# A change to a kernel

A Trainium2 kernel in raw Bass. Each change is traced through the code before it is run; then its result is given, and at the end why.

## The inputs

The reference program's inputs, by name, type and shape:

~~~text
x: float32 [16, 128, 128]
ctx_1024: float32 [16, 128, 128]
g_xattn: float32 [2]
g_ffn: float32 [2]
L0_xattn_w_q: float32 [128, 128]
L0_xattn_b_q: float32 [128]
L0_xattn_w_k: float32 [128, 128]
L0_xattn_b_k: float32 [128]
L0_xattn_w_v: float32 [128, 128]
L0_xattn_b_v: float32 [128]
L0_xattn_w_o: float32 [128, 128]
L0_xattn_b_o: float32 [128]
L0_ffn_gate_w: float32 [128, 64]
L0_ffn_shared_gate_w: float32 [128, 1]
L0_ffn_shared_gate_up_w: float32 [128, 512]
L0_ffn_shared_down_w: float32 [256, 128]
L0_ffn_expert_gate_up_w: float32 [64, 128, 128]
L0_ffn_expert_down_w: float32 [64, 64, 128]
L1_xattn_Wq: float32 [128, 128]
L1_xattn_bq: float32 [128]
L1_xattn_Wk: float32 [128, 128]
L1_xattn_bk: float32 [128]
L1_xattn_Wv: float32 [128, 128]
L1_xattn_bv: float32 [128]
L1_xattn_Wo: float32 [128, 128]
L1_xattn_bo: float32 [128]
L1_ffn_W: float32 [128, 128]
L1_ffn_b: float32 [128]
L1_ffn_V_r: float32 [128, 32]
L1_ffn_C: float32 [128, 32]
~~~

## The kernel

This version passes the check below. Parts that the changes do not touch are left out, as marked.

~~~python
from contextlib import ExitStack
import numpy as np
import concourse.bass as bass
from concourse import mybir
F32 = mybir.dt.float32
F16 = mybir.dt.float16
BF16 = mybir.dt.bfloat16
I32 = mybir.dt.int32
I16 = mybir.dt.int16
ALU = mybir.AluOpType
ACT = mybir.ActivationFunctionType
AXX = mybir.AxisListType.X
P = 128
NB = 16
D = 128
T = NB * P
HEADS, DH = 16, 8
G = 4
J = 4
SCALE = float(DH) ** -0.5
EXPERTS, TOPK, CAP = 64, 8, 64
# ... lines 22 to 24 left out
EG = 16
NG = EXPERTS // EG
DIG = 8
# ... lines 28 to 30 left out
C_ID, C_TRI, C_QUAD, C_OWN, C_DIG, C_TOK, C_TOK8 = 0, 128, 256, 260, 276, 284, 300
NCONST = 316
def shape_constants():
    c = np.zeros((P, NCONST), np.float32)
    p = np.arange(P)
    c[:, C_ID:C_ID + P] = np.eye(P)
    c[:, C_TRI:C_TRI + P] = p[:, None] < p[None, :]
    for j in range(J):
        c[:, C_QUAD + j] = p // 32 == j
    c[:, C_OWN:C_OWN + EG] = p[:, None] % EG == np.arange(EG)[None, :]
    c[:, C_DIG:C_DIG + DIG] = np.arange(DIG)
    c[:, C_TOK:C_TOK + NB] = p[:, None] + P * np.arange(NB)[None, :] + 1
    c[:, C_TOK8:C_TOK8 + NB] = TOPK * (p[:, None] + P * np.arange(NB)[None, :]) - TOPK * np.arange(NB)[None, :] - 1
    return c
def program(nc, x, ctx, consts, wqkvo, bcol, brow, gates, gate_w, sgu, sdown, egu, edown,
            ffn_wt, ffn_vt, ffn_ct, out):
    with ExitStack() as es:
        def sb(name, shape, dt=F32):
            return es.enter_context(nc.sbuf_tensor(name, shape, dt))
        def sem(name):
            return es.enter_context(nc.semaphore(name))
        bank = [es.enter_context(nc.psum_tensor(f"bank{i}", [P, 512], F32)) for i in range(8)]
        table = nc.dram_tensor("token_table", (T + 1, ROW), F32).ap()
        parts = nc.dram_tensor("expert_parts", (T * TOPK, D), F32).ap()
        X = sb("X", [P, NB, D])
        CON = sb("CON", [P, NCONST])
        W = sb("W", [P, 2, 4, D])
        BC = sb("BC", [P, 2, 3])
        WV = [W[:, layer, 2, :] for layer in range(2)]
        WV_slots = [bass.AP(v.tensor, v.offset + 16, [v.ap[0], [32, J], [-16, 2], [1, 16]]) for v in WV]
        NBO = 3 * D
        BIG = sb("BIG", [P, 8192])
        BR = BIG[:, 0:NBO]
        BR_rest = BIG[:, NBO:2 * NBO]
        BR_part = BIG[:, 2 * NBO:3 * NBO].bitcast(BF16).rearrange("p (k n) -> p k n", k=2)
        B3 = sb("B3", [P, NBO], BF16)
        GT = sb("GT", [P, 4])
        TH = sb("TH", [P, 4])
        ones_b = sb("ones_b", [P, P], BF16)
        negid_b = sb("negid_b", [P, P], BF16)
        tri_b = sb("tri_b", [P, P], BF16)
        off_b = sb("off_b", [P, P], BF16)
        ident = CON[:, C_ID:C_ID + P]
        CXB = sb("CXB", [P, 2, D])
        XN = sb("XN", [P, 2, D])
# ... lines 76 to 85 stand in the diff
        NM = sb("NM", [P, G, J], BF16)
        E = STORE_B[:, :].rearrange("p (g n) -> p g n", g=G)
        CT = sb("CT", [P, 4, 2, 32])
        CT_v = CT[:, :, :, :].rearrange("p b r w -> p b (r w)")[:, :, 16:48].rearrange("p b (s d) -> p b s d", d=DH)
        CT_den = bass.AP(CT_v.tensor, CT_v.offset - 16, [CT_v.ap[0], [64, 4], [48, 2], [1, 2]])
        RD = sb("RD", [P, 4, G, 1])
        CS = sb("CS", [P, 4, G, DH])
        CN = sb("CN", [P, 2, D])
        STATS = sb("STATS", [P, 2, 6])
        MV = sb("MV", [P, NB, 2])
        RS3 = sb("RS3", [P, NB, 1])
        RS = RS3[:, :, 0]
        VE = sb("VE", [P, NB])
        TB = sb("TB", [P, NB, D])
        WDT = sb("WDT", [P, NB, EXPERTS, 2])
        XNT = sb("XNT", [P, T])
        GW = sb("GW", [P, EXPERTS + 1])
        SGU = sb("SGU", [P, 2 * FS])
        SD = sb("SD", [P, 2, D])
        EGU = sb("EGU", [P, EXPERTS, 2 * FE])
        ED = sb("ED", [P, EXPERTS // 2, D])
        ROUTE = sb("ROUTE", [P, 4, NB, EXPERTS])
        LG = ROUTE[:, 0, :, :]
        STEP = sb("STEP", [P, NB, EXPERTS], BF16)
        MASK = sb("MASK", [P, NB, EXPERTS], BF16)
        POS = ROUTE[:, 1, :, :]
        SLOT3 = ROUTE[:, 3, :, :].rearrange("p n e -> p (n e)").bitcast(I16).rearrange("p (w n e) -> p w n e", w=2, n=NB)
        SLOT, HI = SLOT3[:, 0, :, :], SLOT3[:, 1, :, :]
        LOW = sb("LOW", [P, NB, EXPERTS], I16)
        TOP = sb("TOP", [P, NB, 8])
        SUMS3 = sb("SUMS3", [P, NB, 1])
        SUMS = SUMS3[:, :, 0]
        SG = sb("SG", [P, NB])
        HOT = BIG[:, :].bitcast(F16).rearrange("p (w n g s e) -> p w n g s e", w=2, n=NB, g=NG, s=DIG)
        GA = BIG[:, :].rearrange("p (c r) -> p c r", r=ROW)
        IDX = sb("IDX", [P, NG, DIG, EG])
        IDF = sb("IDF", [P, CH])
        IDI = sb("IDI", [P, CH], I32)
        OWNP = sb("OWNP", [P, DIG, 2, EG])
        WD = sb("WD", [P, CH, 2])
        DST = sb("DST", [P, CH], I32)
        XG = STORE_A[:, :].rearrange("p (b s n) -> p b s n", b=2, s=DIG)
        TG = sb("TG", [P, 512])
        H1 = sb("H1", [P, 512])
        AH = sb("AH", [P, EG // 2, 2, CAP])
        YT = sb("YT", [P, DIG, DIG, EG // 2, 2])
        YS = ROUTE[:, :, :, :].rearrange("p a n e -> p (a n e)").rearrange("p (c d) -> p c d", d=D)
        TS_ = STORE_B[:, 0:1024].rearrange("p (c n) -> p c n", c=2)
        HS = STORE_B[:, 1024:2048].rearrange("p (c n) -> p c n", c=2)
        SH = sb("SH", [P, 4, D])
        PART = YS[:, 0:4 * TOPK, :].rearrange("p (b k) d -> p b (k d)", b=4)
        HALF = H1[:, :]
        QUARTER = TG[:, 0:256]
        YSUM = sb("YSUM", [P, 2, D])
        STATS_T = sb("STATS_T", [P, 2, 6])
        MV_T = sb("MV_T", [P, 2, 2])
        VAR_T = sb("VAR_T", [P, 2, 1])
        RS_T = sb("RS_T", [P, 2, 1])
        minus_half = sb("minus_half", [P, NB])
        FIRST = sb("FIRST", [1, 1])
        NTOP = sb("NTOP", [P, NB])
        TOPX = sb("TOPX", [P, NB, TOPK])
        ZERO = PART[:, 0, :]
        WF = sb("WF", [P, D])
        FWT = sb("FWT", [P, D])
        FVC = sb("FVC", [32, 2, D])
        zrow = sb("zrow", [1, ROW])
        OT = EGU[:, 0:NB, :].rearrange("p (m n) d -> p m n d", m=4)
        ld_con, ld_w, ld_b, ld_moe, ld_ffn = (sem(n) for n in ("ld_con", "ld_w", "ld_b", "ld_moe", "ld_ffn"))
        ld_shared = sem("ld_shared")
        ld_x = [sem(f"ld_x{m}") for m in range(4)]
        ld_w0, sel_zero, vm_zero, sel_set = sem("ld_w0"), sem("sel_zero"), sem("vm_zero"), sem("sel_set")
        cx_in = [sem("cx_in0"), sem("cx_in1")]
        const_set, dve_set, bias_mm, bias_set = sem("const_set"), sem("dve_set"), sem("bias_mm"), sem("bias_set")
        gates_done = sem("gates_done")
# ... lines 161 to 168 stand in the diff
        ctx_turned, ctx_scaled = sem("ctx_turned"), sem("ctx_scaled")
        zero_set, zero_st = sem("zero_set"), sem("zero_st")
        e_var, e_rs, e_xn, e_tr, e_xt = (sem(n) for n in ("e_var", "e_rs", "e_xn", "e_tr", "e_xt"))
        m_lg, m_lgc, m_top, m_exp, m_step, m_mask, m_less = (
            sem(n) for n in ("m_lg", "m_lgc", "m_top", "m_exp", "m_step", "m_mask", "m_less"))
        step_set = sem("step_set")
        m_scan, m_low, m_high, m_numbered, m_slot = (
            sem(n) for n in ("m_scan", "m_low", "m_high", "m_numbered", "m_slot"))
        m_pos, m_hot, m_ids, m_idx = sem("m_pos"), sem("m_hot"), sem("m_ids"), sem("m_idx")
        m_tab, m_tabw = sem("m_tab"), sem("m_tabw")
        g_in = [sem(f"g_in{g}") for g in range(NG)]
        g_tr, g_xt, g_up, g_tanh, g_h1, g_act, g_dn, g_yt, g_bk, g_ys, g_wd, g_own = (
            sem(n) for n in ("g_tr", "g_xt", "g_up", "g_tanh", "g_h1", "g_act", "g_dn", "g_yt", "g_bk", "g_ys", "g_wd", "g_own"))
        y_st = sem("y_st")
        h_mm, h_tanh, h_h1, h_act, h_dn, h_sh, h_x = (sem(n) for n in ("h_mm", "h_tanh", "h_h1", "h_act", "h_dn", "h_sh", "h_x"))
        p_in = [sem(f"p_in{b}") for b in range(4)]
        p_first, p_step, p_sum, p_x, p_stat, p_aggr, p_var, p_rs = (
            sem(n) for n in ("p_first", "p_step", "p_sum", "p_x", "p_stat", "p_aggr", "p_var", "p_rs"))
        f_mm, f_x = sem("f_mm"), sem("f_x")
        f_st = sem("f_st")
        x_v = x.rearrange("(n p) d -> p n d", p=P)
        ctx_v = ctx.rearrange("(n p) d -> n p d", p=P)
        out_v = out.rearrange("(m n p) d -> m p n d", p=P, n=4)
        parts_z = parts.rearrange("(b a r) d -> b a (r d)", b=NB, a=P)
        egu_v = egu.rearrange("(b e) h f -> b h e f", b=NB)
        edown_v = edown.rearrange("(b k u) i h -> b (u i) k h", b=NB, u=2)
        parts_v = parts.rearrange("(n p k) d -> n p (k d)", p=P, k=TOPK)
        def wait(eng, semaphore, value):
            if isinstance(value, int) and value <= 0:
                return
            eng.wait_ge(semaphore, value)
        def over_batches(eng, layer, step, peeled=2):
            def pair(i, last):
                for p in range(2):
                    step(i, p, NB * layer + 2 * i + p, last)
            pair(0, False)
            with eng.Fori(1, NB // 2 - peeled) as i:
                pair(i, False)
            for i in range(NB // 2 - peeled, NB // 2):
                pair(i, i == NB // 2 - 1)
        def each_batch(layer, step):
            for b in range(NB):
                step(b // 2, b % 2, NB * layer + b, b == NB - 1)
        block = es.enter_context(nc.Block())
        @block.sync
# ... lines 214 to 270 left out
        def _(pool):
# ... lines 272 to 276 left out
            pool.memset(SEL[:, :, :, :, :], 0.0).then_inc(sel_zero, 1)
            pool.memset(VM[:, :, :, :], 0.0).then_inc(vm_zero, 1)
            pool.wait_ge(vm_zero, 1)
            for s in range(G):
# ... lines 281 to 319 left out
                pool.tensor_tensor(HALF[:, :], PART[:, p, 0:512], PART[:, p, 512:1024], ALU.add).then_inc(p_step, 1)
                pool.wait_ge(p_step, n * 2 - 3)
                pool.tensor_tensor(QUARTER[:, :], HALF[:, 0:256], HALF[:, 256:512], ALU.add).then_inc(p_step, 1)
                pool.wait_ge(p_step, n * 2 - 2)
                wait(pool, p_x, n - 1)
                pool.tensor_tensor(YSUM[:, p % 2, :], QUARTER[:, 0:128], QUARTER[:, 128:256], ALU.add).then_inc(p_sum, 1)
            def tile_rsqrt(p, n):
                pool.wait_ge(p_var, n + 1)
                wait(pool, xn_done, n + (NB - 1))
                pool.tensor_tensor(RS_T[:, p, :], VAR_T[:, p, :], minus_half[:, 0:1], ALU.pow).then_inc(p_rs, 1)
            for p in range(2):
                tile_rsqrt(p, p)
            for p in range(2):
                tile_sum(2 + p, 2 + p, 16)
            for p in range(2):
                tile_rsqrt(p, 2 + p)
                tile_sum(p, 4 + p, 32)
            with pool.Fori(3, NB // 2) as i:
                for p in range(2):
                    tile_rsqrt(p, i * 2 + (p - 2))
                    tile_sum(p, i * 2 + p, i * 16)
            for p in range(2):
                tile_rsqrt(p, NB - 2 + p)
            rsqrt_of_variances(7, 0, 12)
            rsqrt_of_variances(8, 12, NB - 1)
            rsqrt_of_variances(9, NB - 1, NB)
        @block.tensor
        def _(pe):
            def output_biases():
                pe.wait_ge(ld_w, 16)
                pe.wait_ge(ld_ffn, 48)
                for layer in range(2):
                    pe.matmul(bank[6][:, layer * D:(layer + 1) * D], BC[:, layer, 2:3].to_broadcast([P, P]),
                              W[:, layer, 3, :], start=True, stop=True)
                pe.matmul(bank[6][:, 2 * D:3 * D], FVC[:, 0, :], FVC[:, 1, :], start=True, stop=True).then_inc(bias_mm, 1)
            def transposes(layer, i, p, B, o=4):
                wait(pe, xn_done, B + 1)
                pe.wait_ge(cx_in[p], i * 16 + (NB // 2 * layer + 1) * 16)
                pe.transpose(bank[o][:, 0:D], XN[:, p, :], ident)
                pe.transpose(bank[o][:, D:2 * D], CXB[:, p, :], ident).then_inc(tr_mm, 1)
            def v_project(layer, p, B, o=5):
                pe.matmul(bank[o][:, 0:D], XC[:, p, D:2 * D], WV_slots[layer], start=True, stop=True).then_inc(v_mm, 1)
            def qk_project(layer, p, B):
                wait(pe, xc_done, B + 1)
                for which in range(2):
# ... lines 365 to 380 stand in the diff
                                 start=True, stop=True)
            def score_matmul(p, g, c):
                u = slice(32 * g, 32 * g + 32)
# ... lines 384 to 391 stand in the diff
                        if c == J - 1:
                            mm.then_inc(max_mm, 1)
            def max_and_scores(pm, hm, p, h, B):
                wait(pe, max_got, B * 4 + (2 * h + 2))
                wait(pe, exp_done, B * 4 + 2 * h)
                for c in range(J):
                    for u in range(2):
                        mm = max_matmul(pm, 2 * hm + u, c)
                        if c == J - 1:
                            mm.then_inc(max_mm, 1)
                    for u in range(2):
                        score_matmul(p, 2 * h + u, c)
            def last_scores(p, h, B):
                wait(pe, max_got, B * 4 + (2 * h + 2))
                wait(pe, exp_done, B * 4 + 2 * h)
                for c in range(J):
                    for u in range(2):
                        score_matmul(p, 2 * h + u, c)
            def subtract_max(p, h, B):
                for g in (2 * h, 2 * h + 1):
                    t = bank[2 + g % 2]
                    for c in range(J):
                        mm = pe.matmul(t[:, c * P:(c + 1) * P], NM[:, g, c:c + 1].to_broadcast([P, P]), negid_b[:, :],
                                       start=False, stop=(c == J - 1), skip_group_check=True)
                    mm.then_inc(score_mm, 1)
            def weighted(p, h, B):
                if h == 0:
                    wait(pe, v_done, B + 1)
                    wait(pe, ctx_turned, B)
                wait(pe, exp_done, B * 4 + (2 * h + 2))
                for g in (2 * h, 2 * h + 1):
                    r, slot = g // 2, (g + 2) % G
                    for j in range(J):
                        mm = pe.matmul(bank[6][32 * j:32 * j + 32, r * P:(r + 1) * P], VM[:, p, slot, 32 * j:32 * j + 32],
                                       E[:, g, j * P:(j + 1) * P], start=(g == 0), stop=(g % 2 == 1), skip_group_check=True)
                    mm.then_inc(pv_mm, 1)
            def o_project(layer, p, B):
                wait(pe, ctx_done, B + 1)
                off = layer * D
                pe.matmul(bank[7][:, 3 * D:4 * D], CN[:, p, :], W[:, layer, 3, :], start=True, stop=False)
                pe.matmul(bank[7][:, 3 * D:4 * D], ones_b[:, :], B3[:, off:off + D], start=False, stop=True).then_inc(o_mm, 1)
            def transposed_tiles(layer, m):
                pe.wait_ge(e_xn, 5 * layer + m + 1)
                wait(pe, e_xt, 4 * layer + m)
                for n in range(4):
                    if 4 * m + n == NB - 1:
                        pe.wait_ge(e_xn, 5 * layer + 5)
                    mm = pe.transpose(bank[4][:, n * P:(n + 1) * P], TB[:, 4 * m + n, 0:D], ident)
                mm.then_inc(e_tr, 1)
            def logits(m):
                pe.wait_ge(ld_shared, 48)
                pe.wait_ge(e_xt, m + 1)
                for n in range(4):
                    t = 4 * m + n
                    mm = pe.matmul(bank[m][:, n * 65:(n + 1) * 65], XNT[:, t * P:(t + 1) * P], GW[:, :],
                                   start=True, stop=True)
                mm.then_inc(m_lg, 1)
            def last_products(m):
                pe.wait_ge(e_xt, 4 + m + 1)
                for n in range(4):
                    t = 4 * m + n
                    pe.matmul(bank[m][:, n * P:(n + 1) * P], XNT[:, t * P:(t + 1) * P], WF[:, :],
                              start=True, stop=False)
                    mm = pe.matmul(bank[m][:, n * P:(n + 1) * P], ones_b[:, :], B3[:, 2 * D:NBO],
                                   start=False, stop=True)
                mm.then_inc(f_mm, 1)
            next_products = (logits, last_products)
            def attention(layer):
                B0 = NB * layer
                pe.wait_ge(ld_con, 16)
                transposes(layer, 0, 0, B0)
                if layer == 0:
                    pe.wait_ge(ld_w0, 32)
                else:
                    pe.wait_ge(ld_w, 16)
                qk_project(layer, 0, B0)
                v_project(layer, 0, B0, 6)
                transposes(layer, 0, 1, B0 + 1, 5)
                if layer == 0:
                    pe.wait_ge(sel_set, 1)
                pe.wait_ge(xc_done, B0 + 2)
                stacks(B0)
                qk_project(layer, 1, B0 + 1)
                pe.wait_ge(v_done, B0 + 1)
                transposes(layer, 1, 0, B0 + 2, 6)
                first_max_pass(B0)
                stacks(B0 + 1)
                def step(i, p, B, last):
                    q = 1 - p
                    b = 2 * i + p if isinstance(i, int) else None
                    end = b == NB - 1
                    for h in range(2):
# ... lines 484 to 491 stand in the diff
                        subtract_max(p, h, B)
                        if h == 0:
                            if b is None or b + 2 < NB:
                                wait(pe, split_done, B + 2)
                                if b is None or b >= 3:
# ... lines 497 to 506 stand in the diff
                                output_biases()
                            if end:
# ... lines 509 to 520 stand in the diff
                                transposed_tiles(layer, 1)
                            if b == 1 and layer == 0:
                                pe.wait_ge(const_set, 4)
                                pe.wait_ge(bias_set, 3)
                        if h == 1:
                            weighted(p, 0, B)
                        elif b != 0:
                            weighted(q, 1, B - 1)
                over_batches(pe, layer, step)
                weighted(1, 1, B0 + NB - 1)
                o_project(layer, 0, B0 + NB - 2)
                transposed_tiles(layer, 2)
                pe.wait_ge(max_got, 4 * (B0 + NB))
                next_products[layer](0)
                next_products[layer](1)
                o_project(layer, 1, B0 + NB - 1)
                next_products[layer](2)
            attention(0)
            def shared_up(m, c):
                for w in range(2):
                    pe.matmul(bank[4 * c + w][:, :], SGU[:, (2 * w + c) * P:(2 * w + c + 1) * P],
                              XNT[:, m * 512:(m + 1) * 512], start=True, stop=True).then_inc(h_mm, 1)
            def shared_down(m):
                pe.wait_ge(h_act, 2 * m + 2)
                for n in range(4):
                    for c in range(2):
                        mm = pe.matmul(bank[4][:, n * P:(n + 1) * P], HS[:, c, n * P:(n + 1) * P], SD[:, c, :],
                                       start=(c == 0), stop=(c == 1))
                mm.then_inc(h_dn, 1)
            pe.wait_ge(m_mask, 2)
            chosen = MASK[:, 0:8, :]
            pe.wait_ge(ctx_turned, NB)
            pe.matmul(bank[6][:, :], tri_b[:, :], chosen, start=True, stop=False)
            for t in range(7):
                pe.matmul(bank[6][:, (t + 1) * 64:512], ones_b[:, :], MASK[:, t:t + 1, :].to_broadcast([P, 7 - t, 64]),
                          start=False, stop=False)
            pe.matmul(bank[6][:, :], off_b[:, :], chosen, start=False, stop=True).then_inc(m_pos, 1)
            transposed_tiles(0, 3)
            pe.wait_ge(x_done, NB)
            for t in range(8):
                pe.matmul(bank[7][:, :], ones_b[:, :], MASK[:, t:t + 1, :].to_broadcast([P, 8, 64]),
                          start=(t == 0), stop=False)
            logits(3)
            def token_numbers(t):
                pe.wait_ge(m_high, t // 8 + 1)
                if t < 12:
# ... lines 567 to 569 left out
                for g in range(NG):
                    mm = pe.matmul(bank[5][:, g * P:(g + 1) * P], HOT[:, 0, t, g, :, :],
                                   HOT[:, 1, t, g, :, :], start=(t == 0 and g == 0),
                                   stop=(t == NB - 1), skip_group_check=True)
                return mm
# ... lines 575 to 583 left out
            for t in range(4, NB):
                mm = token_numbers(t)
            mm.then_inc(m_ids, 1)
            def expert_in(g):
                pe.wait_ge(g_in[g], 16 * DIG)
                for h in range(2):
# ... lines 590 to 593 left out
                    for s in range(4):
                        mm = pe.transpose(bank[6 + h][:, s * P:(s + 1) * P], GA[:, g * DIG + 4 * h + s, 0:D], ident)
                    mm.then_inc(g_tr, 1)
            def expert_up(g):
                pe.wait_ge(g_xt, 2 * g + 2)
                wait(pe, g_act, g)
                for k in range(EG // 2):
                    for w in range(2):
                        for u in range(2):
                            e = 2 * k + u
                            mm = pe.matmul(bank[2 + w][64 * u:64 * u + 64, k * CAP:(k + 1) * CAP],
# ... lines 605 to 607 left out
                mm.then_inc(g_up, 1)
            def expert_down(g):
                pe.wait_ge(g_act, g + 1)
                wait(pe, g_yt, g)
                for k in range(EG // 2):
                    mm = pe.matmul(bank[k // 4][:, k % 4 * P:(k % 4 + 1) * P], ED[:, g * (EG // 2) + k, :],
                                   AH[:, k, :, :], start=True, stop=True)
                mm.then_inc(g_dn, 1)
            def expert_back(g):
                pe.wait_ge(g_yt, g + 1)
                pe.wait_ge(g_xt, (4, 6, 8, 8)[g])
                for h in range(2):
                    if g == 3:
                        pe.wait_ge(g_ys, 4 + h + 1)
                    for s in range(4):
                        mm = pe.transpose(bank[6 + h][:, s * P:(s + 1) * P],
                                          YT[:, 4 * h + s, :, :, :].rearrange("p a k u -> p (a k u)"), ident)
                    mm.then_inc(g_bk, 1)
# ... lines 626 to 644 left out
            expert_in(2)
            expert_down(1)
            expert_up(2)
            expert_back(1)
            expert_in(3)
            expert_down(2)
            expert_up(3)
            expert_back(2)
            expert_down(3)
            expert_back(3)
            pe.wait_ge(g_yt, NG)
            shared_up(2, 0)
            pe.wait_ge(h_sh, 2)
            shared_up(2, 1)
            pe.wait_ge(h_act, 5)
            shared_down(2)
            shared_up(3, 0)
            pe.wait_ge(h_sh, 3)
            shared_up(3, 1)
            shared_down(3)
            pe.wait_ge(g_xt, 2 * NG)
            pe.wait_ge(g_ys, 2 * NG)
            attention(1)
            transposed_tiles(1, 3)
            last_products(3)
        @block.scalar
        def _(act):
            act.dma_start(W[:, 0, :, :], wqkvo[:, 0, :, :]).then_inc(ld_w0, 16)
            act.dma_start(BC[:, :, :], bcol).then_inc(ld_w0, 16)
            act.wait_ge(const_set, 1)
            act.activation(FIRST[:, :], ones_b[0:1, 0:1], ACT.Tanh)
            act.dma_start(W[:, 1, :, :], wqkvo[:, 1, :, :]).then_inc(ld_w, 16)
            act.dma_start(GT[:, :], gates.rearrange("(a n) -> a n", a=1).to_broadcast([P, 4])).then_inc(ld_b, 16)
            act.dma_start(BR[:, :], brow.rearrange("(a n) -> a n", a=1).to_broadcast([P, NBO])).then_inc(ld_b, 16)
            act.dma_start(FWT[:, :], ffn_wt).then_inc(ld_ffn, 16)
            act.dma_start(FVC[:, 0, :], ffn_vt).then_inc(ld_ffn, 16)
            act.dma_start(FVC[:, 1, :], ffn_ct).then_inc(ld_ffn, 16)
            def transposed(p, B, o=4):
                wait(act, tr_mm, B + 1)
                wait(act, v_mm, B - 1)
                act.activation(XC[:, p, :], bank[o][:, 0:2 * D], ACT.Copy).then_inc(xc_done, 1)
            def values(p, B, o=5):
                wait(act, v_mm, B + 1)
                wait(act, pv_mm, B * 4 - 4)
                act.activation(VM_blocks[p], bank[o][:, 0:D].rearrange("p (j g d) -> p j g d", j=J, g=G),
# ... lines 690 to 709 stand in the diff
                act.activation(E[:, g, :], bank[2 + g % 2][:, :], ACT.Exp, scale=SCALE).then_inc(exp_done, 1)
            def transposed_tiles(layer, m):
                act.wait_ge(e_tr, 4 * layer + m + 1)
                act.activation(XNT[:, m * 512:(m + 1) * 512], bank[4][:, :], ACT.Copy).then_inc(e_xt, 1)
            def logits(m):
                act.wait_ge(zero_st, 16 * (NB + 1))
                act.wait_ge(m_lg, m + 1)
                v = bank[m][:, 0:260].rearrange("p (n e) -> p n e", n=4)
                act.activation(SG[:, 4 * m:4 * m + 4], v[:, :, EXPERTS], ACT.Copy)
                act.activation(LG[:, 4 * m:4 * m + 4, :], v[:, :, 0:EXPERTS], ACT.Copy).then_inc(m_lgc, 1)
            def attention(layer):
                B0 = NB * layer
                transposed(0, B0)
                if layer == 0:
                    act.wait_ge(vm_zero, 1 + G)
                    act.wait_ge(ld_w0, 32)
# ... lines 726 to 737 stand in the diff
                def step(i, p, B, last):
                    q = 1 - p
                    b = 2 * i + p if isinstance(i, int) else None
                    end = b == NB - 1
                    for h in range(2):
                        exponentials(2 * h, B)
                        exponentials(2 * h + 1, B)
                        if h == 0:
                            if b is None or b + 2 < NB:
                                high_parts(layer, B + 2)
                            if b is None or b + 3 < NB:
                                transposed(q, B + 3)
                            if not end:
                                values(q, B + 1)
                            else:
# ... lines 753 to 760 stand in the diff
                each_batch(layer, step)
                if layer == 0:
                    for m in range(2):
                        logits(m)
            attention(0)
            def logit_exponentials(m):
                act.wait_ge(m_top, m + 1)
                for t in range(4 * m, 4 * m + 4):
                    ins = act.activation(WDT[:, t, :, 0], LG[:, t, :], ACT.Exp, bias=NTOP[:, t:t + 1])
                ins.then_inc(m_exp, 1)
            logits(2)
            transposed_tiles(0, 3)
            for m in range(2):
                logit_exponentials(m)
            logits(3)
            act.wait_ge(m_lgc, 4)
            act.activation(SG[:, :], SG[:, :], ACT.Tanh, scale=0.5).then_inc(m_less, 1)
            for t in range(12):
                if t == 8:
                    for m in (2, 3):
                        logit_exponentials(m)
                act.wait_ge(m_low, t // 8 + 1)
                act.activation(HOT[:, 1, t, :, :, :], HOT[:, 1, t, :, :, :], ACT.Copy,
                               scale=CON[:, C_TOK + t:C_TOK + t + 1]).then_inc(m_hot, 1)
            act.wait_ge(m_less, 2)
            act.activation(TOPX[:, :, :], TOPX[:, :, :], ACT.Exp).then_inc(m_less, 1)
            def shared_tanh(m, c):
                act.wait_ge(h_mm, 4 * m + 2 * c + 1)
                wait(act, h_h1, 2 * (m - 1) + c + 1)
                act.activation(TS_[:, c, :], bank[4 * c][:, :], ACT.Tanh, scale=0.5).then_inc(h_tanh, 1)
            def expert_in(g):
                for h in range(2):
                    act.wait_ge(g_tr, 2 * g + h + 1)
                    wait(act, g_up, g - 1)
                    act.activation(XG[:, g % 2, 4 * h:4 * h + 4, :],
                                   bank[6 + h][:, :].rearrange("p (s n) -> p s n", s=4), ACT.Copy).then_inc(g_xt, 1)
            def expert_tanh(g):
                act.wait_ge(g_up, g + 1)
                wait(act, g_h1, g)
                act.activation(TG[:, :], bank[2][:, :], ACT.Tanh, scale=0.5).then_inc(g_tanh, 1)
            def expert_out(g):
                act.wait_ge(g_dn, g + 1)
                wait(act, g_bk, 2 * g)
                for b in range(2):
                    ins = act.activation(YT[:, :, :, :, :].rearrange("p s a k u -> p (s a) k u")[:, :, 4 * b:4 * b + 4, :],
                                         bank[b][:, :].rearrange("p (k u n) -> p n k u", k=4, u=2), ACT.Copy)
# ... lines 807 to 828 left out
        def _(dve):
# ... lines 830 to 878 left out
            rows = ident.rearrange("p (g j d) -> p g j d", j=J, g=G)
            for part in range(2):
                for t in range(2):
                    for which, term in ((0, 2 * t + part), (1, 2 * part + t)):
                        out_rows = SEL[:, which, part, :, :].rearrange("p g (j t d) -> p g j t d", j=J, t=4)
# ... lines 884 to 907 left out
            def maxima(g, B):
                wait(dve, score_mm, B * 4 + (g - 3))
# ... lines 910 to 912 left out
            def low_parts(layer, B):
                wait(dve, hi_done, B + 1)
                for which in range(2):
                    ins = dve.scalar_tensor_tensor(out=HL[:, which, 1, :], in0=bank[7][:, which * D:(which + 1) * D],
                                                   scalar=BC[:, layer, which:which + 1], in1=HL[:, which, 0, :],
                                                   op0=ALU.add, op1=ALU.subtract)
                ins.then_inc(split_done, 1)
# ... lines 920 to 926 left out
            def scale_context(B):
                wait(dve, recip_done, B + 1)
                dve.tensor_tensor(CS[:, :, :, :], CT_v, RD[:, :, :, :].to_broadcast([P, 4, G, DH]),
                                  ALU.mult).then_inc(ctx_scaled, 1)
            def turn_back(p, B):
                wait(dve, ctx_scaled, B + 1)
                dve.transpose(CN[:, p, :], CS[:, :, :, :].rearrange("p b s d -> p (b s d)")).then_inc(ctx_done, 1)
# ... lines 934 to 956 left out
            def best(m):
                c = slice(4 * m, 4 * m + 4)
# ... lines 959 to 972 left out
            def attention(layer):
                B0 = NB * layer
                def first_sum(n):
                    dve.wait_ge(p_in[n], 16)
                    dve.tensor_reduce(YSUM[:, n, :], PART[:, n, :].rearrange("p (k d) -> p d k", k=TOPK), AXX,
                                      ALU.add).then_inc(p_first, 1)
                    dve.wait_ge(p_first, n + 1)
                def first_tile(n):
                    tile_add(n // 2, n % 2, n)
                    before_tile_statistics(n)
                    tile_statistics(n // 2, n % 2, n)
                    before_tile_variance(n)
                    wait(dve, xn_done, n + (NB - 1))
                    tile_variance(n % 2, n)
                    tile_variance_out(n % 2, n)
                if layer > 0:
                    for n in range(2):
                        first_sum(n)
                        first_tile(n)
                        normalised(1, 0, n, B0 + n)
                    low_parts(layer, B0)
                    first_tile(2)
                    normalised(1, 1, 0, B0 + 2)
                else:
                    normalised(0, 1, 0, 2)
                    low_parts(layer, B0)
                    normalised(0, 1, 1, 3)
                low_parts(layer, B0 + 1)
                maxima(0, B0)
                maxima(1, B0)
                if layer > 0:
                    first_tile(3)
                    normalised(1, 1, 1, B0 + 3)
                def step(i, p, B, last):
                    q = 1 - p
                    b = 2 * i + p
                    end = b == NB - 1
                    ahead = b + 4 < NB
                    tiles = layer == 1 and ahead
                    n = B + (4 - NB)
                    if b >= 2:
                        reciprocals(B - 2)
                    maxima(2, B)
                    if tiles:
                        tile_add(i + 2, p, n)
                    maxima(3, B)
                    if b >= 2:
                        scale_context(B - 2)
                    if tiles:
                        before_tile_statistics(n)
# ... lines 1023 to 1032 stand in the diff
                    if b != 0:
                        turn_context(q, B - 1)
                    if tiles:
                        tile_variance_out(p, n)
                    if layer == 0 and b == 0:
                        output_biases()
                        bias_high_part()
                        dve.wait_ge(ld_x[1], 16)
                        input_statistics(4, 8)
                        dve.wait_ge(mv_done, 8)
                        variances(4, 8)
                    if layer == 0 and b == 1:
                        bias_low_part()
                        bias_rows()
                    if b == NB - 2:
                        dve.wait_ge(mv_done, NB * (layer + 1) + 12)
                        variances(0, 12)
                    if end:
                        next_tiles(layer, 2)
                    if not end:
                        maxima(0, B + 1)
                        maxima(1, B + 1)
                    if layer == 0 and b < 2:
                        dve.wait_ge(e_rs, 2 + b)
                    if ahead:
                        normalised(layer, i + 2, p, B + 4)
                    if b >= 2:
                        residual(layer, i - 1, p, B - 2)
                        before_statistics(layer, B - 2)
                        statistics(layer, i - 1, p, B - 2)
                    if layer == 0 and b == 0:
                        for m in (2, 3):
                            dve.wait_ge(ld_x[m], 16)
                        input_statistics(8, NB)
                        dve.wait_ge(mv_done, NB)
                        variances(8, NB)
                        bias_middle_part()
                    if b == NB - 2:
                        next_tiles(layer, 0)
                        next_tiles(layer, 1)
                each_batch(layer, step)
                n = NB // 2 - 1
                B1 = B0 + NB - 1
                reciprocals(B1 - 1)
                mean_variance(layer, n - 1, 1, B1 - 2)
                scale_context(B1 - 1)
                turn_back(0, B1 - 1)
# ... lines 1080 to 1086 left out
                turn_back(1, B1)
# ... lines 1088 to 1109 left out
            def slots(h):
                c = slice(8 * h, 8 * h + 8)
# ... lines 1112 to 1117 left out
            def one_hots(w, digit, h, done):
                c = slice(8 * h, 8 * h + 8)
# ... lines 1120 to 1122 left out
                ins.then_inc(done, 1)
# ... lines 1124 to 1176 left out
            def expert_hidden(g):
# ... lines 1178 to 1182 left out
                for u in range(2):
                    r = slice(64 * u, 64 * u + 64)
# ... lines 1185 to 1224 left out
def kernel(x, ctx_1024, g_xattn, g_ffn, L0_xattn_w_q, L0_xattn_b_q, L0_xattn_w_k, L0_xattn_b_k, L0_xattn_w_v,
# ... lines 1226 to 1236 left out
    data = {
# ... lines 1238 to 1240 left out
        "wqkvo": np.stack([np.stack(w[0:4], 1) for w in layers], 1),
        "bcol": np.stack([np.stack(w[4:7], 1) for w in layers], 1),
# ... lines 1243 to 1263 left out
~~~

## The check

Each version is built for the chip and then run in the instruction-level simulator with its race detector on. The run must end, and the outputs must be finite and agree with the reference within bounds. A version can fail by a data race, a semaphore race, a deadlock, NaN or inf, wrong values, a read of memory that it has not written, or a refusal by the build. The simulator fills memory that was never written with NaN and refuses most reads of bytes that still belong to an earlier tile.

## Change 1, to the kernel above

~~~diff
--- before.py
+++ after.py
@@ -76,10 +76,10 @@
         XC = sb("XC", [P, 2, 2 * D])
         HL = sb("HL", [P, 2, 2, P], F16)
         SEL = sb("SEL", [P, 2, 2, G, P], F16)
-        QS = sb("QS", [P, 2, G, P], F16)
+        QKS = sb("QKS", [P, 2, 2, G, P], F16)
+        QS, KS = QKS[:, :, 0, :, :], QKS[:, :, 1, :, :]
         STORE_A = sb("STORE_A", [P, 2048])
         STORE_B = sb("STORE_B", [P, 2048])
-        KS = sb("KS", [P, 2, G, P], F16)
         VM = sb("VM", [P, 2, G, D])
         VM_p = VM[:, :, :, :].rearrange("p b g d -> p b (g d)")
         VM_blocks = [bass.AP(v.tensor, v.offset, [v.ap[0], [32, J], [D + DH, G], [1, DH]]) for v in (VM_p[:, 0, :], VM_p[:, 1, :])]
@@ -161,8 +161,8 @@
         max_mm, max_got, score_mm, exp_done, pv_mm = (sem(n) for n in ("max_mm", "max_got", "score_mm", "exp_done", "pv_mm"))
         xn_done, tr_mm, xc_done = sem("xn_done"), sem("tr_mm"), sem("xc_done")
         qk_mm, hi_done, split_done = sem("qk_mm"), sem("hi_done"), sem("split_done")
-        qs_mm, q_stacked = sem("qs_mm"), sem("q_stacked")
-        ks_mm, k_stacked = sem("ks_mm"), sem("k_stacked")
+        low_mm, low_stacked = sem("low_mm"), sem("low_stacked")
+        high_mm, high_stacked = sem("high_mm"), sem("high_stacked")
         v_mm, v_done = sem("v_mm"), sem("v_done")
         recip_done, ctx_done, o_mm, x_done, stat_done, mv_done = (
             sem(n) for n in ("recip_done", "ctx_done", "o_mm", "x_done", "stat_done", "mv_done"))
@@ -365,16 +365,18 @@
                     mm = pe.matmul(bank[7][:, which * D:(which + 1) * D], W[:, layer, which, :],
                                    XC[:, p, which * D:(which + 1) * D], start=True, stop=True)
                 mm.then_inc(qk_mm, 1)
-            def stack(which, done, o):
-                for g in range(G):
-                    for part in range(2):
-                        mm = pe.matmul(bank[o][:, g * P:(g + 1) * P], SEL[:, which, part, g, :], HL[:, which, part, :],
-                                       start=(part == 0), stop=(part == 1))
-                mm.then_inc(done, 1)
             def stacks(B):
                 wait(pe, split_done, B + 1)
-                stack(0, qs_mm, 4)
-                stack(1, ks_mm, 5)
+                for which in range(2):
+                    for n in range(2):
+                        for part in range(2):
+                            for tile, done in ((0, low_mm), (1, high_mm)):
+                                r = slice(64 * tile, 64 * tile + 64)
+                                c = (2 * which + n) * P
+                                mm = pe.matmul(bank[4 + tile][:, c:c + P], SEL[r, which, part, 2 * tile + n, :],
+                                               HL[r, which, part, :], start=(part == 0), stop=(part == 1))
+                                if (which, n, part) == (1, 1, 1):
+                                    mm.then_inc(done, 1)
             def max_matmul(p, g, c):
                 u = slice(32 * g, 32 * g + 32)
                 return pe.matmul(bank[g % 2][:, c * P:(c + 1) * P], QS[u, p, c, :], KS[u, p, c, :],
@@ -384,8 +386,8 @@
                 return pe.matmul(bank[2 + g % 2][:, c * P:(c + 1) * P], KS[u, p, c, :], QS[u, p, c, :],
                                  start=(c == 0), stop=False, skip_group_check=True)
             def first_max_pass(B):
-                wait(pe, q_stacked, B + 1)
-                wait(pe, k_stacked, B + 1)
+                wait(pe, low_stacked, B + 1)
+                wait(pe, high_stacked, B + 1)
                 for c in range(J):
                     for g in range(2):
                         mm = max_matmul(0, g, c)
@@ -484,8 +486,8 @@
                         if h == 0:
                             max_and_scores(p, 1, p, 0, B)
                         elif not end:
-                            wait(pe, q_stacked, B + 2)
-                            wait(pe, k_stacked, B + 2)
+                            wait(pe, low_stacked, B + 2)
+                            wait(pe, high_stacked, B + 2)
                             max_and_scores(q, 0, p, 1, B)
                         else:
                             last_scores(p, 1, B)
@@ -497,10 +499,10 @@
                                     wait(pe, stat_done, B + (NB - 2))
                                 qk_project(layer, p, B + 2)
                             if not end:
-                                wait(pe, k_stacked, B + 2)
+                                wait(pe, high_stacked, B + 2)
                                 v_project(layer, q, B + 1)
                             if b is None or b + 3 < NB:
-                                wait(pe, q_stacked, B + 2)
+                                wait(pe, low_stacked, B + 2)
                                 transposes(layer, i + 1 + p, q, B + 3)
                             if b == 0 and layer == 0:
                                 pe.wait_ge(xc_done, 3)
@@ -509,12 +511,14 @@
                                 transposed_tiles(layer, 0)
                         else:
                             if b is None or b + 2 < NB:
+                                wait(pe, split_done, B + 3)
+                            if b is None or b >= 2:
+                                o_project(layer, p, B - 2)
+                            if b is None or b + 2 < NB:
                                 wait(pe, v_done, B + 2)
                                 if b is None or b + 3 < NB:
                                     wait(pe, xc_done, B + 4)
                                 stacks(B + 2)
-                            if b is None or b >= 2:
-                                o_project(layer, p, B - 2)
                             if b == 0 and layer == 0:
                                 pe.wait_ge(bias_set, 2)
                             if end:
@@ -690,20 +694,17 @@
                                ACT.Copy).then_inc(v_done, 1)
             def high_parts(layer, B):
                 wait(act, qk_mm, B + 1)
-                wait(act, ks_mm, B)
+                wait(act, low_mm, B)
+                wait(act, high_mm, B)
                 act.activation(HL[:, 0, 0, :], bank[7][:, 0:D], ACT.Identity, bias=BC[:, layer, 0:1])
                 act.activation(HL[:, 1, 0, :], bank[7][:, D:2 * D], ACT.Identity,
                                bias=BC[:, layer, 1:2]).then_inc(hi_done, 1)
-            def q_stack_out(p, B):
-                wait(act, qs_mm, B + 1)
+            def stacks_out(p, B):
                 wait(act, score_mm, B * 4 - 4)
-                act.activation(QS[:, p, :, :].rearrange("p g q -> p (g q)"), bank[4][:, :],
-                               ACT.Copy).then_inc(q_stacked, 1)
-            def k_stack_out(p, B, o=5):
-                wait(act, ks_mm, B + 1)
-                wait(act, score_mm, B * 4 - 4)
-                act.activation(KS[:, p, :, :].rearrange("p g k -> p (g k)"), bank[o][:, :],
-                               ACT.Copy).then_inc(k_stacked, 1)
+                for tile, mm, done in ((0, low_mm, low_stacked), (1, high_mm, high_stacked)):
+                    wait(act, mm, B + 1)
+                    act.activation(QKS[:, p, :, 2 * tile:2 * tile + 2, :].rearrange("p w n q -> p w (n q)"),
+                                   bank[4 + tile][:, :].rearrange("p (w n) -> p w n", w=2), ACT.Copy).then_inc(done, 1)
             def exponentials(g, B):
                 wait(act, score_mm, B * 4 + (g + 1))
                 wait(act, pv_mm, B * 4 + (g - 3))
@@ -726,12 +727,10 @@
                 high_parts(layer, B0)
                 transposed(1, B0 + 1, 5)
                 values(0, B0, 6)
-                q_stack_out(0, B0)
-                k_stack_out(0, B0)
+                stacks_out(0, B0)
                 high_parts(layer, B0 + 1)
                 transposed(0, B0 + 2, 6)
-                q_stack_out(1, B0 + 1)
-                k_stack_out(1, B0 + 1)
+                stacks_out(1, B0 + 1)
                 if layer == 0:
                     act.wait_ge(ld_b, 32)
                     act.activation(TH[:, :], GT[:, :], ACT.Tanh).then_inc(gates_done, 1)
@@ -753,8 +752,7 @@
                                 transposed_tiles(layer, 0)
                         else:
                             if b is None or b + 2 < NB:
-                                q_stack_out(p, B + 2)
-                                k_stack_out(p, B + 2)
+                                stacks_out(p, B + 2)
                             if end:
                                 transposed_tiles(layer, 1)
                                 transposed_tiles(layer, 2)
@@ -1023,10 +1021,10 @@
                         tile_statistics(i + 2, p, n)
                     if b >= 3:
                         mean_variance(layer, (b - 3) // 2, q, B - 3)
+                    if b >= 2:
+                        turn_back(p, B - 2)
                     if b + 2 < NB:
                         low_parts(layer, B + 2)
-                    if b >= 2:
-                        turn_back(p, B - 2)
                     if tiles:
                         before_tile_variance(n)
                         tile_variance(p, n)
~~~

### Trace

**Step 1. The hunks in order.**
- H1: `QS` and `KS` become views of one fp16 tensor `QKS [P, 2, 2, G, P]`, and the separate `KS` goes.
- H2: `qs_mm/q_stacked/ks_mm/k_stacked` are replaced by `low_mm/low_stacked/high_mm/high_stacked`.
- H3: `stacks` now issues 64-row matmuls, tile 0 into bank 4 and tile 1 into bank 5.
- H4, H5: `first_max_pass` and the h=1 branch wait on the new semaphores.
- H6: `v_project` (bank 5) waits for `high_stacked`, and `transposes` (bank 4) for `low_stacked`.
- H7: at h=1, PE waits `split_done` B+3, then runs `o_project` (bank 7), then `stacks(B + 2)`.
- H8: `high_parts` waits on both new mm semaphores, and `stacks_out` replaces two copies.
- H9, H10: ACT call sites.
- H11: on DVE, `turn_back` moves ahead of `low_parts`.

**Step 2. Does the new tensor fit, and do the views match?** `QKS` takes 2·2·4·128·2 = 4096 bytes per partition. The old pair took 2048 each, so growth is zero. `QS[u, p, c, :]` indexes [P, 2, G, P] as before, and `KS` is the same view 512 elements further on within each p. The readers `max_matmul` and `score_matmul` need no new shape.

**Step 3. Do 64 rows carry every term?** The fill uses `rows = ident.rearrange("p (g j d) -> p g j d", ...)`, so stack g is nonzero only in rows 32g to 32g+31. Tile 0 has r = 0..63 and stacks `2 * tile + n` = 0, 1, which live in rows 0..31 and 32..63. Tile 1 has r = 64..127 and stacks 2, 3, rows 64..95 and 96..127. The dropped rows multiplied zeros. Both operands start at partition 0 or 64 with 64 rows, and the output is all 128 partitions. The Trainium skill's TensorE page allows starts at 0/32/64/96, and 0 and 64 are among them.

**Step 4. Accumulation bits in banks 4 and 5.** First trips: which=0, n=0, part 0: bank 4 columns 0..127 start, then bank 5 columns 0..127 start. Part 1 adds to each. Next n=1 starts columns 128..255. The last, which=1, n=1, is at columns 384..511. A start clears bits across its bank, but the previous column group there has already received part 1. No group is open twice in a bank.

**Step 5. Can the two row tiles collide?** The Trainium skill's PSUM page warns that two TensorE writes from different row tiles into one bank raise a collision. Row tile 0 only meets `bank[4]` and row tile 1 only `bank[5]`, by `bank[4 + tile]`. Neighbours on PE are `o_project` (128 rows, bank 7) before and `weighted` (bank 6) after. In the prelude `first_max_pass` writes banks 0 and 1. None of these writes shares a bank with the two row tiles.

**Step 6. Does the copy unpack what was written?** Bank columns are (which, n, q). ACT reads `"p (w n) -> p w n", w=2`, shape [P, 2, 256]. The destination `QKS[:, p, :, 2*tile:2*tile+2, :]` has n step 128 and q step 1, so `(n q)` merges to 256. which=0 lands in QS stacks 2·tile and 2·tile+1, which=1 in KS. Two ACT copies fill all of slot p before both counters rise. PSUM is only read here, so the fp16 output goes to SBUF.

**Step 7. Increments.** At (1,1,1) tile 0 increments `low_mm` and tile 1 `high_mm`, once each per batch. The skill states that matmuls complete in program order, so `low_mm` B+1 covers every bank 4 write of batch B. ACT may read bank 4 while the last bank 5 matmul runs; the banks differ. Each semaphore has a single incrementer on one engine.

**Step 8. Overwrite of HL.** `high_parts(B)` writes HL part 0 after `low_mm` B and `high_mm` B, meaning stacks(B-1) is complete. B=0 waits nothing; B=1 waits 1; B=17 waits 17, reached after stacks(16) in layer 1's prelude. DVE's `low_parts` follows `hi_done`, so part 1 is covered through ACT.

**Step 9. Overwrite of QKS.** Slot p for batch B was last read by scores of B-2. `wait(act, score_mm, B * 4 - 4)` equals 4(B-2)+4. B=2 gives 4, B=16 gives 60, B=17 gives 64. The max pass of B-2 precedes those scores on PE. One wait ahead of both copies is enough.

**Step 10. Reuse of banks 4 and 5.** At B=0, h=0, `v_project` writes bank 5 after `high_stacked` 2 and `transposes` bank 4 after `low_stacked` 2: the copies of stacks(1). At h=1, stacks(2) waits `v_done` 2 for bank 5 and `xc_done` 4 for bank 4. At b=13 there is no transpose; bank 4 was last read by the copy of stacks(14), and `low_stacked` B+2 = 15 was waited at the start of h=1. At b=15 `transposed_tiles` uses bank 4 after batch 15's copy, waited for at b=14. In the prelude `xc_done` B0+2 guards both banks before stacks(B0), and `first_max_pass` waits for both copies before stacks(B0+1).

**Step 11. Bank 7, with turn_back moved.** `low_parts` and `high_parts` read bank 7 columns 0..255, and `o_project` writes columns 384..511 of the same bank. With `turn_back` first, `ctx_done` no longer implies that `low_parts(B + 2)` has read. Is there an unordered pair? PE now executes `wait(pe, split_done, B + 3)` ahead of `o_project(layer, p, B - 2)`. At b=2 that is 5, the increment of low_parts(4), which itself waited for `hi_done` 5. In the loop `b is None` takes the same branch, b=2..11. At b=13 it is 16. At b=14 and 15 there is no low_parts to protect against. The pair is ordered.

**Step 12. Residual against PE on bank 7.** At b>=3 `qk_project` waits `stat_done` B+14, batch B-3's statistics. At b=15, `o_project(13)` waits `ctx_done`, whose turn_back(13) follows residual(12) of step 14 on the DVE queue. The latter's order there did not change.

**Step 13. CN and CS.** turn_back(B-2) waits `ctx_scaled` B-1, from `scale_context(B - 2)` earlier in the same step. CN[p] was read by o_project(B-4), and residual(B-4), which consumes that product, ran on DVE in step B-2. The bodies of `residual` and `turn_context` are left out; the move does not put turn_back before either of those calls' old places.

**Step 14. Deadlock?** At b=2, h=1, PE waits for low_parts(4). DVE needs ACT's high_parts(4), which needs `qk_mm` 5 from PE's h=0, already issued, and both mm counters at 4, from stacks(3) of step 1. turn_back(0) precedes low_parts(4), so `ctx_done` 1 is met by then. In the prelude ACT's `stacks_out(0)` needs only stacks(0), and `stacks_out(1)` needs stacks(1), which PE issues after the first copy. `transposed(0, 2, 6)` sits between them and PE issued its transposes before the first max pass. No cycle.

**Step 15. Weighing.** No fault was met. The riskiest new access is `o_project` writing bank 7 while DVE may still be in `low_parts`; `wait(pe, split_done, B + 3)` before it closes it. Next is the row-tiled pair, kept apart by `bank[4 + tile]`. Left-out lines touching the old names cannot be checked. The forecast is that the version passes.

Verdict before the run: it passes the check (chance of passing: 90 in 100).

### Result

The version passed the check.

## Why change 1 passed

A near version failed with a data race:

~~~text
PsumBankConflict: PSUM bank conflict (core 0): PE WRITE(bank7) and the earlier Activation READ(bank7) both use PSUM bank 7, partitions 0-31, and nothing orders them: the earlier instruction is Activation instruction #46 and engine PE is only synchronized with Activation instructions through #44.
Prior Instruction I-3101 : ACT Activation out=[dt.float16@HL_set+256:[[512, 128], [1, 128]]] in=[dt.float32@bank7_set+128:[[512, 128], [1, 128]], dt.float32@BC_set+1:[[6, 128], [1, 1]], 1, 0] func=ActivationFunctionType.Identity  update:S[hi_done]++1
[cut]
~~~

From that version to this one:

~~~diff
--- before.py
+++ after.py
@@ -511,4 +511,6 @@
                                 transposed_tiles(layer, 0)
                         else:
+                            if b is None or b + 2 < NB:
+                                wait(pe, split_done, B + 3)
                             if b is None or b >= 2:
                                 o_project(layer, p, B - 2)
~~~

The easiest place to break is bank 7. `high_parts(B + 2)` on ACT and `low_parts(B + 2)` on DVE read its columns 0 to 255, while `o_project(B - 2)` writes columns 384 to 511 of the same bank.

In the earlier code `stacks(B + 2)` stood before `o_project`, and its wait on `split_done` B+3 protected the write. `turn_back` also stood behind `low_parts`, so `ctx_done` implied those reads too. The change moves both.

Only `wait(pe, split_done, B + 3)` before `o_project` now orders them. `low_parts` increments `split_done` after its reads, and waits for `hi_done` itself, so one wait covers both engines.

The near version lacks exactly that wait. Its message names a PE write to bank 7 against the ACT Identity read at `bank7_set+128` that updates `hi_done`, the second copy in `high_parts`. The PE write is likely `o_project`, whose id is cut.

The rule is the PSUM skill page's: TensorE and another engine must not access one bank and quadrant together, even at disjoint columns. The message applies it.

The row-tiled pair stays apart through `bank[4 + tile]`, since that page bars different row tiles from one bank at the same time.

The trace in hindsight. The forecast was right, and step 11 decided it: it found that `turn_back` no longer covers the reads and closed the pair with the `split_done` wait. The near run confirms that this wait is needed; its message names the ACT reader, which step 11 reaches through `hi_done`. 

Step 3 takes the assignment that fills `SEL` from its printed views; the assignment is left out. Steps 12 and 13 lean on the unprinted bodies of `residual` and `statistics`, and step 13 says so only for `residual` and `turn_context`. The pass settles those doubts for the simulator's checks; for the chip, not run.

To carry over. When a PE write is moved ahead of a block whose wait also protected it, or a DVE increment ahead of the reads it used to imply, check every other engine's access to that PSUM bank, disjoint columns included, for a wait that still precedes the write.
